# A change to a kernel

A Trainium2 kernel in raw Bass. Each change is traced through the code before it is run; then its result is given, and at the end why.

## The kernel

This version passes the check below.

~~~python
from contextlib import ExitStack
import concourse.bass as bass
from concourse import mybir
ALU = mybir.AluOpType
ACT = mybir.ActivationFunctionType
F32 = mybir.dt.float32
F32R = mybir.dt.float32r
AX_X = mybir.AxisListType.X
P = 128
EPS = 1e-5
PATCH, STRIDE = 16, 8
HEADS = 8
TOPK = 42
TAKEN = -2.0
def audio_tower(nc, x, tok_W, tok_b, w_qkv, w_out, b_out, w1, b1, w2, b2, router_w, router_b, out):
    B, T, D = x.shape
    E, _, H = w1.shape
    N = out.shape[1]
    M = N + 1
    HD = D // HEADS
    SCALE = float(HD) ** -0.5
    PAIRS = B // 2
    PN, PM = 2 * N, 2 * M
    TOK = B * N
    GP = 4
    GROUPS = PAIRS // GP
    GN = GP * PN
    TILES = TOK // P
    RT = -(-GN // P)
    rt_cols = [min(k * P, GN - P) for k in range(RT)]
    assert D == P and TOK % P == 0 and H == 2 * P and E * 2 == P and PATCH == 2 * STRIDE
    BLK = 512
    blocks = [(s, min(BLK, TOK - s)) for s in range(0, TOK, BLK)]
    NB = len(blocks)
    NG = NB // 2
    chunks = [(blocks[2 * c][0], blocks[2 * c][1] + blocks[2 * c + 1][1]) for c in range(NG)]
    HALVES = 2 * E
    DROP = E - TOPK
    ROUNDS = -(-DROP // 8)
    LASTDROP = DROP - 8 * (ROUNDS - 1)
    comb_dram = nc.dram_tensor("comb_scratch", (E, TOK), F32).ap()
    with ExitStack() as ctx:
        def sb(name, shape, dt=F32):
            return ctx.enter_context(nc.sbuf_tensor(name, shape, dt))
        def sem(name):
            return ctx.enter_context(nc.semaphore(name))
        ps = ctx.enter_context(nc.psum_tensor("ps", [P, 8, BLK], F32))
        ident = sb("ident", [P, P])
        ones_mean = sb("ones_mean", [P, P])
        ones_row = sb("ones_row", [1, P])
        centring = sb("centring", [P, P])
        eps_cols = sb("eps_cols", [P, GP])
        ones_sq = sb("ones_sq", [P, P])
        head_mask = sb("head_mask", [P, HEADS])
        parity_mask = sb("parity_mask", [PN, 2, HD])
        W_raw = sb("W_raw", [P, D * PATCH])
        bias_cols = sb("bias_cols", [P, 2])
        wqkv_sb = sb("wqkv_sb", [P, 3 * D])
        wout_sb = sb("wout_sb", [P, D])
        rw_sb = sb("rw_sb", [P, E])
        rb_sb = sb("rb_sb", [1, E])
        b1_raw = sb("b1_raw", [P, P])
        b1T = sb("b1T", [P, HALVES])
        b2_sb = sb("b2_sb", [E, D])
        b1_col = sb("b1_col", [P, 4, 1])
        zeros2 = sb("zeros2", [P, 4])
        pool_tick = sb("pool_tick", [P, 1])
        hT = sb("hT", [P, TOK])
        xn = sb("xn", [P, TOK])[:, :]
        combT_sb = sb("combT_sb", [E, TOK])
        inv = sb("inv", [P, 2, GP])
        minus_half = sb("minus_half", [P, GP])
        dve_tick = sb("dve_tick", [P, 1])
        q_st = sb("q_st", [P, 2, 2, 64])
        x_st = sb("x_st", [P, 2, 2, 2, N])
        gbuf = sb("gbuf", [P, 2, TOK])
        cbuf = sb("cbuf", [P, 2, TOK])
        SLOT = max(TOK, STRIDE * GP * PM)
        parts_hi = sb("parts_hi", [P, 2 * SLOT], F32R)
        parts_lo = sb("parts_lo", [P, 2 * SLOT], F32R)
        g_hi = parts_hi[:, 0:2 * TOK].rearrange("p (s n) -> p s n", s=2)
        g_lo = parts_lo[:, 0:2 * TOK].rearrange("p (s n) -> p s n", s=2)
        x_hi = sb("x_hi", [P, TOK], F32R)
        x_lo = sb("x_lo", [P, TOK], F32R)
        w_raw = sb("w_raw", [P, 2, 2 * H])
        w_hi = sb("w_hi", [P, 2, 2 * H], F32R)
        w_lo = sb("w_lo", [P, 2, 2 * H], F32R)
        gflat = gbuf[:, :, :].rearrange("p a b -> p (a b)")
        cflat = cbuf[:, :, :].rearrange("p a b -> p (a b)")
        xin = gflat[:, 0:GP * STRIDE * D].rearrange("p (a b) -> p a b", a=GP)
        XTN = STRIDE * GP * PM
        xT_hi = parts_hi[:, 0:2 * XTN].rearrange("p (s r a m) -> p s r a m", s=2, r=STRIDE, a=GP)
        xT_lo = parts_lo[:, 0:2 * XTN].rearrange("p (s r a m) -> p s r a m", s=2, r=STRIDE, a=GP)
        WT_hi = x_hi[:, 0:PATCH * P].rearrange("p (f e) -> p f e", f=PATCH)
        WT_lo = x_lo[:, 0:PATCH * P].rearrange("p (f e) -> p f e", f=PATCH)
        xc, sq, diag = (cflat[:, k * GN:(k + 1) * GN] for k in range(3))
        at = [0]
        def carve(cols):
            at[0] += cols
            return cflat[:, at[0] - cols:at[0]]
        k_blk = carve(4 * HEADS * N).rearrange("p (s b h n) -> p s b h n", s=2, b=2, h=HEADS)
        v_blk = carve(8 * D).rearrange("p (s b d) -> p s b d", s=4, b=2)
        prob = carve(4 * HEADS * N).rearrange("p (s h n) -> p s h n", s=4, h=HEADS)
        pT = carve(8 * P).rearrange("p (s c n) -> p s c n", s=2, c=4)
        assert at[0] <= 2 * TOK
        o_st = gflat[:, 0:2 * PN].rearrange("p (s n) -> p s n", s=2)
        smax = gflat[:, 320:320 + 2 * HEADS].rearrange("p (s h) -> p s h", s=2)
        ssum = gflat[:, 352:352 + 2 * HEADS].rearrange("p (s h) -> p s h", s=2)
        xc2, sq2, diag2 = (gflat[:, TOK + k * GN:TOK + (k + 1) * GN] for k in range(3))
        xg = gflat[:, TOK + 3 * GN:TOK + 4 * GN]
        GW = RT * E
        comb = W_raw[:, 0:GROUPS * GW]
        rflat = sb("rflat", [P, 3 * GW + 12 * RT])
        rp, rs, re = (rflat[:, k * GW:(k + 1) * GW].rearrange("p (t e) -> p t e", e=E) for k in range(3))
        rw = 3 * GW
        rtop = rflat[:, rw:rw + 8 * RT].rearrange("p (t k) -> p t k", k=8)
        rmax, rinv, rneg, rsum = (rflat[:, rw + (8 + k) * RT:rw + (9 + k) * RT] for k in range(4))
        combT = combT_sb[:, :]
        yT = gflat[:, 0:TOK]
        y_st = cflat[:, 0:TOK].rearrange("p (t d) -> p t d", d=D)
        s_const = sem("s_const")
        s_bias = sem("s_bias")
        s_small = sem("s_small")
        s_wraw = sem("s_wraw")
        s_wt = sem("s_wt")
        s_wt_hi = sem("s_wt_hi")
        s_wt_lo = sem("s_wt_lo")
        s_xzero = sem("s_xzero")
        s_xin = [sem(f"s_xin{p}") for p in range(GP)]
        s_xt = sem("s_xt")
        s_xt_hi = sem("s_xt_hi")
        s_xt_lo = sem("s_xt_lo")
        s_tok = sem("s_tok")
        s_tok_out = sem("s_tok_out")
        ln = {k: sem(f"s_ln_{k}") for k in ("xc", "sq", "var", "ve", "inv", "diag", "wide", "xn")}
        at_s = {k: sem(f"s_at_{k}") for k in ("xst", "qk", "q", "k", "vm", "s", "mx", "sub", "exp", "sum", "rec", "p", "t", "pt", "o",
                                              "ost", "pr", "res", "zero")}
        r_s = {k: sem(f"s_r_{k}") for k in ("xh", "xl", "lg", "dve", "sub", "act", "neg", "inv", "ex", "cw", "t", "ct", "b2")}
        s_dram = [sem(f"s_dram{c}") for c in range(3)]
        s_b1t = sem("s_b1t")
        s_b1 = sem("s_b1")
        w_loaded = [sem(f"w_loaded{s}") for s in range(2)]
        c_loaded = [sem(f"c_loaded{s}") for s in range(2)]
        c_first = [[sem(f"c_first{e}{c}") for c in range(3)] for e in range(2)]
        s_acc = sem("s_acc")
        w_split = sem("w_split")
        s_tick = sem("s_tick")
        s_centring = sem("s_centring")
        b1_ready = sem("b1_ready")
        w_hi_done = sem("w_hi_done")
        up_done = sem("up_done")
        gelu_done = sem("gelu_done")
        mul_done = sem("mul_done")
        hi_done = sem("hi_done")
        lo_done = sem("lo_done")
        down_done = sem("down_done")
        s_y = sem("s_y")
        s_yt = sem("s_yt")
        s_yst = sem("s_yst")
        s_out = sem("s_out")
        LAG = 5
        def runs(t, lag):
            return t is None or lag <= t < PAIRS + lag
        def turns(eng, attend, norm, route, finish=lambda i, q, t=None: None):
            for t in range(3 * GP):
                attend(t, t % 4, t)
                if t >= 2 * GP:
                    norm(0, GROUPS, t % 4)
                finish(t, t % 4, t)
            with eng.Fori(3, GROUPS) as j:
                for q in range(4):
                    attend(4 * j + q, q)
                    norm(j - 2, GROUPS + j - 2, q)
                    route(j - 3, q)
                    finish(4 * j + q, q)
            for t in range(PAIRS, PAIRS + 2 * GP):
                attend(t, t % 4, t)
                norm(t // 4 - 2, GROUPS + t // 4 - 2, t % 4)
                route(t // 4 - 3, t % 4)
                finish(t, t % 4, t)
        COMBINED = {PAIRS + 1: (0, 1), PAIRS + 2: (2, 3), PAIRS + 4: (4,), PAIRS + 5: (5,)}
        block = ctx.enter_context(nc.Block())
        OUT_TILES = [(t, min(t + 4, TILES)) for t in range(0, TILES, 4)]
        XT_STEPS = 2 * GP
        EX2 = E // 2 - 1
        @block.sync
        def _(sp):
            nc_ = sp
            nc_.dma_start(W_raw[:, :], tok_W).then_inc(s_wraw, 16)
            sp.wait_ge(s_xzero, 1)
            SPLIT = 32
            def frames(g, p):
                pair = g * GP + p
                rows = x[bass.ds(2 * pair, 2), 0:N * STRIDE, :].rearrange("b (m r) d -> m b (r d)", r=STRIDE)
                sp.dma_start(xin[0:2 * SPLIT, p, :], rows[0:SPLIT, :, :]).then_inc(s_xin[p], 16)
                sp.dma_start(xin[2 * SPLIT:PN, p, :], rows[SPLIT:N, :, :]).then_inc(s_xin[p], 16)
                rest = x[bass.ds(2 * pair, 2), N * STRIDE:T, :].rearrange("b r d -> b (r d)")
                sp.dma_start(xin[PN:PM, p, 0:(T - N * STRIDE) * D], rest).then_inc(s_xin[p], 16)
            for p in range(GP):
                frames(0, p)
            small = [(bias_cols[:, 0:1], tok_b.rearrange("(p a) -> p a", a=1)),
                     (bias_cols[:, 1:2], b_out.rearrange("(p a) -> p a", a=1)),
                     (wqkv_sb[:, :], w_qkv), (wout_sb[:, :], w_out), (rw_sb[:, :], router_w),
                     (rb_sb[:, :], router_b.rearrange("(a e) -> a e", a=1)),
                     (b1_raw[:, :], b1.rearrange("e (j h) -> (e j) h", j=2)), (b2_sb[:, :], b2)]
            for dst, src in small:
                sp.dma_start(dst, src).then_inc(s_small, 16)
            def weights(e, slot):
                sp.dma_start(w_raw[:, slot, 0:H], w1[bass.ds(e, 1), :, :].rearrange("a d h -> d (a h)")).then_inc(w_loaded[slot], 16)
                sp.dma_start(w_raw[:, slot, H:2 * H].rearrange("p (j d) -> p j d", j=2),
                             w2[bass.ds(e, 1), :, :].rearrange("a (j p) d -> p (a j) d", j=2)).then_inc(w_loaded[slot], 16)
            for e in range(2):
                weights(e, e)
            with sp.Fori(1, GROUPS) as g:
                for p in range(GP):
                    sp.wait_ge(s_xt, (g - 1) * XT_STEPS + 2 * p + 2)
                    frames(g, p)
            def combine(e, slot):
                sp.dma_start(cbuf[:, slot, :], comb_dram[bass.ds(e, 1), :].to_broadcast([P, TOK])).then_inc(c_loaded[slot], 16)
            for c, (s, n) in enumerate(chunks):
                sp.wait_ge(r_s["ct"], -(-(s + n) // GN))
                if c == 0:
                    sp.wait_ge(at_s["res"], PAIRS)
                sp.dma_start(comb_dram[:, s:s + n], combT[:, s:s + n]).then_inc(s_dram[c], 16)
                sp.wait_ge(s_dram[c], 16)
                for e in range(2):
                    sp.dma_start(cbuf[:, e, s:s + n], comb_dram[e:e + 1, s:s + n].to_broadcast([P, n])).then_inc(c_first[e][c], 16)
            with sp.Fori(0, EX2) as i:
                for slot in range(2):
                    sp.wait_ge(w_split, 2 * i + slot + 1)
                    weights(2 * i + 2 + slot, slot)
                    sp.wait_ge(mul_done, (2 * i + slot + 1) * 2 * NG)
                    combine(2 * i + 2 + slot, slot)
            rows = out.rearrange("b n d -> (b n) d").rearrange("(t p) d -> p t d", p=P)
            for c, (t0, t1) in enumerate(OUT_TILES):
                sp.wait_ge(s_yst, c + 1)
                sp.dma_start(rows[:, t0:t1, :], y_st[:, t0:t1, :]).then_inc(s_out, 16)
            sp.wait_ge(s_out, 16 * len(OUT_TILES))
        @block.gpsimd
        def _(pool):
            pool.memset(gflat[:, 0:GP * STRIDE * D], 0.0).then_inc(s_xzero, 1)
            pool.memset(pool_tick[:, :], 0.0).then_inc(s_tick, 1)
            pool.memset(ident[:, :], 0.0).then_inc(s_const, 1)
            pool.memset(ones_mean[:, :], 1.0 / D).then_inc(s_const, 1)
            pool.memset(ones_row[:, :], 1.0).then_inc(s_const, 1)
            pool.memset(eps_cols[:, :], EPS).then_inc(s_const, 1)
            pool.memset(minus_half[:, :], -0.5).then_inc(s_const, 1)
            pool.memset(ones_sq[:, :], 1.0).then_inc(s_const, 1)
            pool.memset(head_mask[:, :], 1.0).then_inc(s_const, 1)
            pool.memset(parity_mask[:, :, :], 1.0).then_inc(s_const, 1)
            pool.memset(zeros2[:, :], 0.0).then_inc(s_const, 1)
            pool.wait_ge(s_const, 9)
            pool.affine_select(out=ident[:, :], in_=ident[:, :], compare_op=ALU.not_equal, fill=1.0, base=0,
                               pattern=[[-1, P]], channel_multiplier=1).then_inc(s_const, 1)
            pool.affine_select(out=head_mask[:, :], in_=head_mask[:, :], compare_op=ALU.is_ge, fill=0.0, base=0,
                               pattern=[[-HD, HEADS]], channel_multiplier=1).then_inc(s_const, 1)
            pool.affine_select(out=parity_mask[:, 0, :], in_=parity_mask[:, 0, :], compare_op=ALU.is_ge, fill=0.0,
                               base=N - 1, pattern=[[0, HD]], channel_multiplier=-1).then_inc(s_const, 1)
            pool.affine_select(out=parity_mask[:, 1, :], in_=parity_mask[:, 1, :], compare_op=ALU.is_ge, fill=0.0,
                               base=-N, pattern=[[0, HD]], channel_multiplier=1).then_inc(s_const, 1)
            pool.wait_ge(s_const, 13)
            pool.affine_select(out=head_mask[:, :], in_=head_mask[:, :], compare_op=ALU.is_ge, fill=0.0, base=HD - 1,
                               pattern=[[HD, HEADS]], channel_multiplier=-1).then_inc(s_const, 1)
            pool.wait_ge(s_const, 14)
            def invert(n, a, dg):
                pool.wait_ge(ln["ve"], n + 1)
                pool.tensor_tensor(inv[0:PN, 1, :], inv[0:PN, 0, :], minus_half[0:PN, :], ALU.pow).then_inc(ln["inv"], 1)
                pool.wait_ge(ln["inv"], n + 1)
                pool.tensor_tensor(dg[0:PN, :].rearrange("p (a n) -> p a n", a=GP),
                                   ident[0:PN, 0:PN].rearrange("p (a n) -> p a n", a=1).to_broadcast([PN, GP, PN]),
                                   inv[0:PN, 1, :].rearrange("p (a n) -> p a n", n=1).to_broadcast([PN, GP, PN]),
                                   ALU.mult).then_inc(ln["diag"], 1)
            pool.memset(q_st[:, :, :, :], 0.0).then_inc(at_s["zero"], 1)
            def split(e, slot, use):
                first = isinstance(use, int)
                pool.wait_ge(w_loaded[slot], 32 * (use + 1))
                if not first:
                    pool.wait_ge(s_tick, e - 1)
                    pool.wait_ge(down_done, (e - 1) * 2 * NG)
                    pool.tensor_tensor(pool_tick[:, :], eps_cols[:, 0:1], eps_cols[:, 0:1], ALU.add).then_inc(s_tick, 1)
                pool.tensor_copy(w_hi[:, slot, :], w_raw[:, slot, :]).then_inc(w_hi_done, 1)
                pool.wait_ge(w_hi_done, e + 1)
                pool.tensor_tensor(w_lo[:, slot, :], w_raw[:, slot, :], w_hi[:, slot, :].bitcast(F32),
                                   ALU.subtract).then_inc(w_split, 1)
            for e in range(2):
                split(e, e, 0)
            with pool.Fori(0, GROUPS - 1) as g:
                invert(g, 0, diag)
            def stage(i, s):
                src = xn[:, bass.ds(i * PN, PN)].rearrange("p (n b) -> p b n", b=2)
                for c in range(2):
                    pool.tensor_copy(x_st[:, s, :, c, :], src).then_inc(at_s["xst"], 1)
            pool.wait_ge(ln["xn"], 1)
            for i in range(2):
                stage(i, i)
            invert(GROUPS - 1, 0, diag)
            pool.wait_ge(ln["xn"], GROUPS)
            def attend(i, q, t=None):
                if runs(t, 0) and (t is None or t >= 2):
                    pool.wait_ge(at_s["qk"], i - 1)
                    stage(i, q % 2)
                if runs(t, 3):
                    pool.wait_ge(at_s["rec"], i - 2)
                    s = (q - 3) % 4
                    pool.tensor_tensor(prob[:, s, :, :], prob[:, s, :, :],
                                       ssum[:, s % 2, :].rearrange("p (h a) -> p h a", a=1).to_broadcast([P, HEADS, N]),
                                       ALU.mult).then_inc(at_s["p"], 1)
            def norm(g, n, q):
                if q == 3:
                    invert(n, 1, diag2)
            def route(g, q):
                if q == 1:
                    pool.wait_ge(r_s["xh"], g + 1)
                    cols = bass.ds(g * GN, GN)
                    pool.tensor_tensor(x_lo[:, cols], xg, x_hi[:, cols].bitcast(F32), ALU.subtract).then_inc(r_s["xl"], 1)
            turns(pool, attend, norm, route)
            route(GROUPS - 1, 1)
            with pool.Fori(0, EX2) as i:
                for slot in range(2):
                    split(2 * i + 2 + slot, slot, i + 1)
        @block.tensor
        def _(pe):
            pe.wait_ge(s_const, 14)
            pe.wait_ge(s_wraw, 16)
            Wv = W_raw[:, :].rearrange("e (d f) -> e f d", f=PATCH)
            for f in range(PATCH):
                mm = pe.transpose(ps[:, 4 + f // 4, f % 4 * P:(f % 4 + 1) * P], Wv[:, f, :], ident[:, :])
                if f % 4 == 3:
                    mm.then_inc(s_wt, 1)
            def transpose_frames(g, k, first):
                p, half = k // 2, k % 2
                if half == 0:
                    pe.wait_ge(s_xin[p], 48 * (g + 1))
                if not (first and k < 4):
                    pe.wait_ge(s_xt_lo, g * XT_STEPS + k - 3)
                for c in range(4):
                    r = 4 * half + c
                    mm = pe.transpose(ps[:, k % 4, c * PM:(c + 1) * PM], xin[0:PM, p, r * D:(r + 1) * D],
                                      ident[0:PM, 0:PM])
                mm.then_inc(s_xt, 1)
            def embed(g, f, slot):
                r, s = f % STRIDE, f // STRIDE
                hi = xT_hi[:, slot, r, :, 2 * s:2 * s + PN]
                lo = xT_lo[:, slot, r, :, 2 * s:2 * s + PN]
                o = ps[:, 4 + slot, 0:GN]
                pe.matmul(o, WT_hi[:, f, :], lo, start=(f == 0), stop=False)
                pe.matmul(o, WT_lo[:, f, :], hi, start=False, stop=False)
                mm = pe.matmul(o, WT_hi[:, f, :], hi, start=False, stop=(f == PATCH - 1))
                if f == PATCH - 1:
                    mm.then_inc(s_tok, 1)
            def centre(g, n):
                if not (isinstance(n, int) and n == 0):
                    pe.wait_ge(ln["xn"], n)
                pe.matmul(ps[:, 7, 0:GN], centring[:, :], hT[:, bass.ds(g * GN, GN)],
                          start=True, stop=True).then_inc(ln["xc"], 1)
            def variance(n, squares):
                pe.wait_ge(ln["sq"], n + 1)
                for a in range(GP):
                    mm = pe.matmul(ps[0:PN, 7, GN + 2 * a:GN + 2 * a + 1], squares[:, a * PN:(a + 1) * PN], ones_mean[:, 0:1],
                                   start=True, stop=True)
                mm.then_inc(ln["var"], 1)
            def spread(n, dg):
                pe.wait_ge(ln["diag"], n + 1)
                pe.matmul(ps[:, 7, 0:GN], ones_sq[0:PN, :], dg[0:PN, :], start=True, stop=True).then_inc(ln["wide"], 1)
            def tokens(g, slot, last=False, first=False):
                pe.wait_ge(s_xt_lo, (g + 1) * XT_STEPS)
                for k in range(XT_STEPS):
                    if not last:
                        transpose_frames(g + 1, k, False)
                    for f in range(2 * k, 2 * k + 2):
                        embed(g, f, slot)
                    if k == 0 and not first:
                        pe.wait_ge(s_tok_out, g)
                        centre(g - 1, g - 1)
                    if k == 3 and not first:
                        variance(g - 1, sq)
                    if k == 6 and not first:
                        spread(g - 1, diag)
            for k in range(XT_STEPS):
                transpose_frames(0, k, True)
            pe.wait_ge(s_wt_lo, 4)
            pe.wait_ge(s_centring, 1)
            tokens(0, 0, first=True)
            tokens(1, 1)
            tokens(2, 0)
            with pe.Fori(1, GROUPS // 2 - 1) as j:
                tokens(2 * j + 1, 1)
                tokens(2 * j + 2, 0)
            tokens(GROUPS - 1, 1, last=True)
            pe.wait_ge(s_small, 16 * 8)
            def project_in(i, s, first):
                tok = xn[:, bass.ds(i * PN, PN)]
                if not first:
                    pe.wait_ge(at_s["k"], i - 1)
                pe.matmul(ps[:, s, 0:PN], wqkv_sb[:, 0:D], tok, start=True, stop=True)
                pe.matmul(ps[:, s, PN:2 * PN], wqkv_sb[:, D:2 * D], tok, start=True, stop=True)
                pe.wait_ge(at_s["xst"], 2 * i + 2)
                for b in range(2):
                    mm = pe.matmul(ps[0:PN, s, 2 * PN + b * D:2 * PN + (b + 1) * D], x_st[:, s, b, :, :],
                                   wqkv_sb[:, 2 * D:3 * D], start=True, stop=True)
                mm.then_inc(at_s["qk"], 1)
            pe.wait_ge(s_tok_out, GROUPS)
            centre(GROUPS - 1, GROUPS - 1)
            pe.transpose(ps[:, 6, 0:P], b1_raw[:, :], ident[:, :]).then_inc(s_b1t, 1)
            project_in(0, 0, True)
            variance(GROUPS - 1, sq)
            project_in(1, 1, True)
            spread(GROUPS - 1, diag)
            pe.wait_ge(ln["xn"], GROUPS)
            def scores(i, s, first):
                pe.wait_ge(at_s["k"], i + 1)
                if not first:
                    pe.wait_ge(at_s["sub"], i - 1)
                for b in range(2):
                    mm = pe.matmul(ps[64 * b:64 * b + 64, 2 + s, 0:HEADS * N], q_st[:, s, b, :], k_blk[:, s, b, :, :],
                                   start=True, stop=True)
                mm.then_inc(at_s["s"], 1)
            def flip(i, s4, first):
                pe.wait_ge(at_s["p"], i + 1)
                if not first:
                    pe.wait_ge(at_s["pt"], i)
                for c in range(4):
                    mm = pe.transpose(ps[0:PN, 4, c * P:(c + 1) * P], prob[:, s4, 2 * c:2 * c + 2, :], ident[:, :])
                mm.then_inc(at_s["t"], 1)
            def weigh(i, s, vs, first):
                pe.wait_ge(at_s["pt"], i + 1)
                if not first:
                    pe.wait_ge(at_s["ost"], i)
                for c in range(4):
                    for b in range(2):
                        rows = slice(32 * c, 32 * c + 32)
                        mm = pe.matmul(ps[rows, 5, b * N:(b + 1) * N], v_blk[0:PN, vs, b, rows],
                                       pT[0:PN, s, c, 64 * b:64 * b + N], start=True, stop=True)
                mm.then_inc(at_s["o"], 1)
            def project_out(i, s, first):
                pe.wait_ge(at_s["ost"], i + 1)
                if first:
                    pe.wait_ge(s_b1, 1)
                else:
                    pe.wait_ge(at_s["res"], i)
                pe.matmul(ps[:, 6, 0:PN], wout_sb[:, :], o_st[:, s, :], start=True, stop=True).then_inc(at_s["pr"], 1)
            def attend(i, q, t=None):
                if runs(t, 4):
                    weigh(i - 4, q % 2, q % 4, t == 4)
                if runs(t, 0) and (t is None or t >= 2):
                    project_in(i, q % 2, False)
                if runs(t, 1):
                    scores(i - 1, (q - 1) % 2, t in (1, 2))
                if runs(t, 3):
                    flip(i - 3, (q - 3) % 4, t == 3)
                if runs(t, 5):
                    project_out(i - 5, (q - 5) % 2, t == 5)
            def norm(g, n, q):
                if q == 1:
                    pe.wait_ge(at_s["res"], GP * (g + 1))
                    if not (isinstance(g, int) and g == 0):
                        pe.wait_ge(r_s["sub"], g)
                    centre(g, n)
                if q == 2:
                    variance(n, sq2)
                if q == 3:
                    spread(n, diag2)
            def route(g, q):
                if q == 0:
                    pe.wait_ge(ln["xn"], GROUPS + g + 1)
                    pe.matmul(ps[:, 7, 0:RT * E], ones_row[:, :], rb_sb[:, :].rearrange("p (a e) -> p a e", a=1)
                              .to_broadcast([1, RT, E]), start=True, stop=False, skip_group_check=True)
                    for k, at_col in enumerate(rt_cols):
                        mm = pe.matmul(ps[:, 7, k * E:(k + 1) * E], xg[:, at_col:at_col + P], rw_sb[:, :],
                                       start=False, stop=(k == RT - 1), skip_group_check=True)
                    mm.then_inc(r_s["lg"], 1)
            def combine(g, bank):
                pe.wait_ge(r_s["cw"], g + 1)
                for k, at_col in enumerate(rt_cols):
                    mm = pe.transpose(ps[0:E, bank, at_col:at_col + P], comb[:, (g * RT + k) * E:(g * RT + k + 1) * E],
                                      ident[:, :])
                mm.then_inc(r_s["t"], 1)
            def finish(i, q, t=None):
                if t == PAIRS + 1:
                    pe.wait_ge(at_s["k"], PAIRS)
                if t == PAIRS + 2:
                    pe.wait_ge(at_s["sub"], PAIRS)
                if t == PAIRS + 4:
                    pe.wait_ge(at_s["pt"], PAIRS)
                if t == PAIRS + 5:
                    pe.wait_ge(at_s["ost"], PAIRS)
                for g in COMBINED.get(t, ()):
                    combine(g, g)
            turns(pe, attend, norm, route, finish)
            route(GROUPS - 1, 0)
            def up(k0, t, w, free):
                s, n = blocks[t]
                slot, j = w
                if free:
                    pe.wait_ge(gelu_done, k0 + t - 1)
                cols = slice(j * P, (j + 1) * P)
                o = ps[:, 6 + t % 2, 0:n]
                pe.matmul(o, w_hi[:, slot, cols], x_lo[:, s:s + n], start=True, stop=False)
                pe.matmul(o, w_lo[:, slot, cols], x_hi[:, s:s + n], start=False, stop=False)
                pe.matmul(o, w_hi[:, slot, cols], x_hi[:, s:s + n], start=False, stop=True).then_inc(up_done, 1)
            def down(m0, t, w, gs, last=False):
                s, n = blocks[t]
                slot, j = w
                if t % 2 == 0:
                    pe.wait_ge(lo_done, m0 + t // 2 + 1)
                cols = slice(H + j * P, H + (j + 1) * P)
                o = ps[:, t, 0:n]
                pe.matmul(o, w_hi[:, slot, cols], g_lo[:, gs, s:s + n], start=False, stop=False, skip_group_check=True)
                pe.matmul(o, w_lo[:, slot, cols], g_hi[:, gs, s:s + n], start=False, stop=False, skip_group_check=True)
                mm = pe.matmul(o, w_hi[:, slot, cols], g_hi[:, gs, s:s + n], start=False, stop=last, skip_group_check=True)
                if last:
                    mm.then_inc(s_acc, 1)
                elif t % 2 == 1:
                    mm.then_inc(down_done, 1)
            def step(n, q):
                for t in range(NB):
                    if t == 0 and q % 2 == 0:
                        pe.wait_ge(w_split, (n + 2) // 2 if isinstance(n, int) else n[1])
                    nn = n if isinstance(n, int) else n[0]
                    up(nn * NB, t, (q // 2, q % 2), True)
                    pq = (q - 1) % 4
                    down((nn - 1) * NG, t, (pq // 2, pq % 2), pq % 2)
            pe.wait_ge(w_split, 1)
            pe.wait_ge(r_s["sub"], GROUPS)
            pe.wait_ge(r_s["xl"], GROUPS)
            for j in range(2):
                for t in range(NB):
                    up(j * NB, t, (0, j), j or t >= 2)
            for g in range(NB, GROUPS):
                pe.wait_ge(gelu_done, NB + g - 1)
                combine(g, g)
            pe.wait_ge(r_s["ct"], GROUPS)
            for t, (s, n) in enumerate(blocks):
                mm = pe.matmul(ps[:, t, 0:n], b2_sb[:, :], combT[:, s:s + n], start=True, stop=False, skip_group_check=True)
            mm.then_inc(r_s["b2"], 1)
            for t in range(NB):
                down(0, t, (0, 0), 0)
            for n in range(2, 5):
                step(n, n % 4)
            with pe.Fori(1, EX2) as i:
                for q in range(4):
                    step((4 * i + 1 + q, 2 * i + (q + 3) // 2), (1 + q) % 4)
            for n in range(4 * EX2 + 1, HALVES):
                step(n, n % 4)
            for t in range(NB):
                down((HALVES - 1) * NG, t, (1, 1), 1, last=True)
            for c, (t0, t1) in enumerate(OUT_TILES):
                pe.wait_ge(s_y, -(-t1 * P // GN))
                if c >= 2:
                    pe.wait_ge(s_yst, c - 1)
                for t in range(t0, t1):
                    mm = pe.transpose(ps[:, 6 + c % 2, (t - t0) * P:(t - t0 + 1) * P], yT[:, t * P:(t + 1) * P], ident[:, :])
                mm.then_inc(s_yt, 1)
        @block.scalar
        def _(act):
            for c in range(4):
                act.wait_ge(s_wt, c + 1)
                act.activation(WT_hi[:, 4 * c:4 * c + 4, :], ps[:, 4 + c, :].rearrange("p (f e) -> p f e", f=4),
                               ACT.Copy).then_inc(s_wt_hi, 1)
            def frames_hi(g, k, slot):
                act.wait_ge(s_xt, g * XT_STEPS + k + 1)
                p, half = k // 2, k % 2
                act.activation(xT_hi[:, slot, 4 * half:4 * half + 4, p, :],
                               ps[:, k % 4, 0:4 * PM].rearrange("p (r m) -> p r m", r=4), ACT.Copy).then_inc(s_xt_hi, 1)
            def tokens_out(g, slot):
                act.wait_ge(s_tok, g + 1)
                act.activation(hT[:, bass.ds(g * GN, GN)], ps[:, 4 + slot, 0:GN], ACT.Identity,
                               bias=bias_cols[:, 0:1]).then_inc(s_tok_out, 1)
            def square(n, c, squares):
                act.wait_ge(ln["xc"], n + 1)
                act.activation(c, ps[:, 7, 0:GN], ACT.Copy)
                act.activation(squares, ps[:, 7, 0:GN], ACT.Square).then_inc(ln["sq"], 1)
            def tokens(g, slot, last=False, first=False):
                if not first:
                    tokens_out(g - 1, 1 - slot)
                for k in range(XT_STEPS):
                    if not last:
                        frames_hi(g + 1, k, 1 - slot)
                    if k == 2 and not first:
                        square(g - 1, xc, sq)
            for k in range(XT_STEPS):
                frames_hi(0, k, 0)
            act.wait_ge(s_small, 16 * 8)
            tokens(0, 0, first=True)
            with act.Fori(0, GROUPS // 2 - 1) as j:
                tokens(2 * j + 1, 1)
                tokens(2 * j + 2, 0)
            tokens(GROUPS - 1, 1, last=True)
            tokens_out(GROUPS - 1, 1)
            square(GROUPS - 1, xc, sq)
            act.wait_ge(s_b1t, 1)
            act.activation(b1T[:, :], ps[:, 6, 0:P], ACT.Copy).then_inc(s_b1, 1)
            act.wait_ge(at_s["zero"], 1)
            def attend(i, q, t=None):
                if runs(t, 0):
                    act.wait_ge(at_s["qk"], i + 1)
                    s = q % 2
                    act.activation(q_st[:, s, :, 0:N], ps[:, s, 0:PN].rearrange("p (n b) -> p b n", b=2),
                                   ACT.Copy, scale=SCALE)
                    src = ps[0:PN, s, 2 * PN:2 * PN + 2 * D].rearrange("p (c u d) -> p c u d", u=2, d=HD)
                    dst = v_blk[0:PN, q, :, :].rearrange("p b (c u d) -> p (b c) u d", u=2, d=HD)
                    for u in range(2):
                        op = act.activation(dst[:, :, u, :], src[:, :, u, :], ACT.Copy, scale=parity_mask[0:PN, u, 0:1])
                    op.then_inc(at_s["q"], 1)
                if runs(t, 2):
                    act.wait_ge(at_s["sub"], i - 1)
                    s = (q - 2) % 4
                    act.activation(prob[:, s, :, :], prob[:, s, :, :], ACT.Exp).then_inc(at_s["exp"], 1)
            def combine(g, bank):
                act.wait_ge(r_s["t"], g + 1)
                act.activation(combT[:, g * GN:(g + 1) * GN], ps[0:E, bank, 0:GN], ACT.Copy).then_inc(r_s["ct"], 1)
            def finish(i, q, t=None):
                if runs(t, 4):
                    act.wait_ge(at_s["o"], i - 3)
                    act.activation(o_st[:, q % 2, :].rearrange("p (n b) -> p b n", b=2),
                                   ps[:, 5, 0:PN].rearrange("p (b n) -> p b n", b=2), ACT.Copy).then_inc(at_s["ost"], 1)
                if runs(t, 3):
                    act.wait_ge(at_s["t"], i - 2)
                    act.activation(pT[0:PN, (q - 3) % 2, :, :], ps[0:PN, 4, :].rearrange("p (c n) -> p c n", c=4),
                                   ACT.Copy).then_inc(at_s["pt"], 1)
                for g in COMBINED.get(t, ()):
                    combine(g, g)
            def norm(g, n, q):
                if q == 2:
                    square(n, xc2, sq2)
            def route(g, q):
                if q == 1:
                    act.wait_ge(r_s["sub"], g + 1)
                    act.activation(rp, rp, ACT.Exp).then_inc(r_s["act"], 1)
                    act.wait_ge(r_s["act"], g + 1)
                    act.activation(rs[:, :, ::-1], rp, ACT.Copy, scale=-1.0).then_inc(r_s["neg"], 1)
                    act.activation(x_hi[:, bass.ds(g * GN, GN)], xg, ACT.Copy).then_inc(r_s["xh"], 1)
                if q == 2:
                    act.wait_ge(r_s["inv"], g + 1)
                    for k in range(RT):
                        op = act.activation(re[:, k, :], rp[:, k, :], ACT.Exp, scale=rinv[:, k:k + 1], bias=rneg[:, k:k + 1])
                    op.then_inc(r_s["ex"], 1)
            turns(act, attend, norm, route, finish)
            for q in range(3):
                route(GROUPS - 1, q)
            def gelu(n, t, gs, b):
                s, m = blocks[t]
                act.wait_ge(up_done, n * NB + t + 1)
                act.activation(gbuf[:, gs, s:s + m], ps[:, 6 + t % 2, 0:m], ACT.Gelu,
                               bias=b1_col[:, b, :]).then_inc(gelu_done, 1)
            def high(m, c, gs, free):
                s, n = chunks[c]
                act.wait_ge(mul_done, m + 1)
                if free:
                    act.wait_ge(down_done, m + 1 - 2 * NG)
                act.activation(g_hi[:, gs, s:s + n], gbuf[:, gs, s:s + n], ACT.Copy).then_inc(hi_done, 1)
            def step(n, gs, first, early, q=None):
                b = n if q is None else q
                if b % 2 == 0:
                    act.wait_ge(b1_ready, n // 2 + 1 if q is None else 2 * i + q // 2 + 1)
                for c in range(NG):
                    if not early:
                        act.wait_ge(lo_done, (n - 2) * NG + c + 1)
                    gelu(n, 2 * c, gs, b)
                    gelu(n, 2 * c + 1, gs, b)
                    if c == 0:
                        if not first:
                            high(n * NG - 1, NG - 1, 1 - gs, b >= 3 or q is not None)
                    else:
                        high(n * NG + c - 1, c - 1, gs, not early)
            act.wait_ge(b1_ready, 1)
            for n in range(2):
                for t in range(NB):
                    gelu(n, t, n, n)
            for g in range(NB, GROUPS):
                combine(g, g)
            for c in range(NG):
                high(c, c, 0, False)
            for c in range(NG - 1):
                high(NG + c, c, 1, False)
            step(2, 0, False, False)
            step(3, 1, False, False)
            with act.Fori(1, HALVES // 4) as i:
                for q in range(4):
                    step(4 * i + q, q % 2, False, False, q)
            high(HALVES * NG - 1, NG - 1, 1, True)
            for c, (t0, t1) in enumerate(OUT_TILES):
                act.wait_ge(s_yt, c + 1)
                act.activation(y_st[:, t0:t1, :], ps[:, 6 + c % 2, 0:(t1 - t0) * P].rearrange("p (t d) -> p t d", d=D),
                               ACT.Copy).then_inc(s_yst, 1)
        @block.vector
        def _(dve):
            for c in range(4):
                dve.wait_ge(s_wt_hi, c + 1)
                dve.tensor_tensor(WT_lo[:, 4 * c:4 * c + 4, :], ps[:, 4 + c, :].rearrange("p (f e) -> p f e", f=4),
                                  WT_hi[:, 4 * c:4 * c + 4, :].bitcast(F32), ALU.subtract).then_inc(s_wt_lo, 1)
            def frames_lo(g, k, slot):
                dve.wait_ge(s_xt_hi, g * XT_STEPS + k + 1)
                p, half = k // 2, k % 2
                rows = slice(4 * half, 4 * half + 4)
                dve.tensor_tensor(xT_lo[:, slot, rows, p, :], ps[:, k % 4, 0:4 * PM].rearrange("p (r m) -> p r m", r=4),
                                  xT_hi[:, slot, rows, p, :].bitcast(F32), ALU.subtract).then_inc(s_xt_lo, 1)
            def plus_eps(n):
                dve.wait_ge(ln["var"], n + 1)
                dve.tensor_tensor(inv[0:PN, 0, :], ps[0:PN, 7, GN:GN + 2 * GP].rearrange("p (a b) -> p a b", b=2)[:, :, 0],
                                  eps_cols[0:PN, :], ALU.add).then_inc(ln["ve"], 1)
            def normal(dst, n, c):
                dve.wait_ge(ln["wide"], n + 1)
                dve.tensor_tensor(dst, c, ps[:, 7, 0:GN], ALU.mult).then_inc(ln["xn"], 1)
            def tokens(g, slot, last=False, first=False):
                for k in range(XT_STEPS):
                    if not last:
                        frames_lo(g + 1, k, 1 - slot)
                    if k == 4 and not first:
                        plus_eps(g - 1)
                    if k == 7 and not first:
                        normal(xn[:, bass.ds((g - 1) * GN, GN)], g - 1, xc)
            for k in range(XT_STEPS):
                frames_lo(0, k, 0)
            dve.wait_ge(s_const, 14)
            dve.tensor_tensor(centring[:, :], ident[:, :], ones_mean[:, :], ALU.subtract).then_inc(s_centring, 1)
            tokens(0, 0, first=True)
            with dve.Fori(0, GROUPS // 2 - 1) as j:
                tokens(2 * j + 1, 1)
                tokens(2 * j + 2, 0)
            tokens(GROUPS - 1, 1, last=True)
            plus_eps(GROUPS - 1)
            normal(xn[:, (GROUPS - 1) * GN:GROUPS * GN], GROUPS - 1, xc)
            dve.wait_ge(s_const, 14)
            dve.wait_ge(ln["xn"], GROUPS)
            def hidden_biases(e, slot):
                dve.tensor_tensor(b1_col[:, 2 * slot:2 * slot + 2, 0], b1T[:, bass.ds(2 * e, 2)], zeros2[:, 0:2],
                                  ALU.add).then_inc(b1_ready, 1)
            dve.wait_ge(s_b1, 1)
            hidden_biases(0, 0)
            def wide_heads(v):
                return v.rearrange("p (h a) -> p h a", a=1).to_broadcast([P, HEADS, N])
            def mask(i, s):
                dve.wait_ge(at_s["q"], i + 1)
                for b in range(2):
                    src = ps[:, s, PN:2 * PN].rearrange("p (n b) -> p b n", b=2)[:, b:b + 1, :]
                    op = dve.tensor_tensor(k_blk[:, s, b, :, :], src.to_broadcast([P, HEADS, N]),
                                           wide_heads(head_mask[:, :]), ALU.mult)
                op.then_inc(at_s["k"], 1)
            def shift(i, s, s4):
                sc = ps[:, 2 + s, 0:HEADS * N].rearrange("p (h n) -> p h n", h=HEADS)
                dve.wait_ge(at_s["s"], i + 1)
                dve.reduce_max(smax[:, s, :], sc, AX_X).then_inc(at_s["mx"], 1)
                dve.wait_ge(at_s["mx"], i + 1)
                dve.tensor_tensor(prob[:, s4, :, :], sc, wide_heads(smax[:, s, :]), ALU.subtract).then_inc(at_s["sub"], 1)
            def total(i, s, first):
                if not first:
                    dve.wait_ge(at_s["p"], i - 1)
                dve.wait_ge(at_s["exp"], i + 1)
                dve.reduce_sum(ssum[:, s % 2, :], prob[:, s, :, :], AX_X).then_inc(at_s["sum"], 1)
                dve.wait_ge(at_s["sum"], i + 1)
                dve.reciprocal(ssum[:, s % 2, :], ssum[:, s % 2, :]).then_inc(at_s["rec"], 1)
            def residual(i):
                dve.wait_ge(at_s["pr"], i + 1)
                own = hT[:, bass.ds(i * PN, PN)]
                dve.scalar_tensor_tensor(out=own, in0=ps[:, 6, 0:PN], scalar=bias_cols[:, 1:2], in1=own,
                                         op0=ALU.add, op1=ALU.add).then_inc(at_s["res"], 1)
            def attend(i, q, t=None):
                if runs(t, 0):
                    mask(i, q % 2)
                if runs(t, 1):
                    shift(i - 1, (q - 1) % 2, (q - 1) % 4)
                if runs(t, 2):
                    total(i - 2, (q - 2) % 4, t in (2, 3))
                if runs(t, 5):
                    residual(i - 5)
            def norm(g, n, q):
                if q == 2:
                    plus_eps(n)
                if q == 3:
                    if not (isinstance(g, int) and g == 0):
                        dve.wait_ge(r_s["xl"], g)
                    normal(xg, n, xc2)
            CHAIN = 2 * ROUNDS + 7
            def wide(v):
                return v.rearrange("p (t a) -> p t a", a=1).to_broadcast([P, RT, E])
            def chain(g, k, op, tick=False):
                op.then_inc(r_s["dve"], 1)
                dve.wait_ge(r_s["dve"], g * CHAIN + k)
                if tick:
                    dve.memset(dve_tick[:, :], 0.0)
            def search(g, rnd, k):
                for t in range(RT):
                    op = dve.max(rtop[:, t, :], rs[:, t, :])
                chain(g, k, op, rnd < ROUNDS - 1)
                if rnd == ROUNDS - 1:
                    k += 1
                    chain(g, k, dve.memset(rtop[:, :, LASTDROP:8], TAKEN), True)
                for t in range(RT):
                    op = dve.match_replace(rs[:, t, :], rtop[:, t, :], rs[:, t, :], TAKEN)
                chain(g, k + 1, op, rnd < ROUNDS - 1)
            def route(g, q):
                if q == 0:
                    scores = ps[:, 7, 0:RT * E].rearrange("p (t e) -> p t e", e=E)
                    dve.wait_ge(r_s["lg"], g + 1)
                    chain(g, 1, dve.reduce_max(rmax, scores, AX_X))
                    dve.tensor_tensor(rp, scores, wide(rmax), ALU.subtract).then_inc(r_s["sub"], 1)
                if q == 1:
                    dve.wait_ge(r_s["act"], g + 1)
                    chain(g, 2, dve.reduce_sum(rsum, rp, AX_X))
                    chain(g, 3, dve.reciprocal(rinv, rsum))
                    dve.wait_ge(r_s["neg"], g + 1)
                    dve.tensor_scalar(rneg, rinv, -1.0, None, ALU.mult).then_inc(r_s["inv"], 1)
                    search(g, 0, 4)
                if q == 2:
                    search(g, 1, 6)
                if q == 3:
                    search(g, 2, 8)
                    dve.wait_ge(r_s["ex"], g + 1)
                    chain(g, 11, dve.scalar_tensor_tensor(out=re, in0=rs[:, :, ::-1], scalar=TAKEN / 2 - 0.5, in1=re,
                                                          op0=ALU.is_gt, op1=ALU.mult))
                    chain(g, 12, dve.reduce_sum(rsum, re, AX_X))
                    chain(g, 13, dve.reciprocal(rsum, rsum))
                    dve.tensor_tensor(comb[:, bass.ds(g * GW, GW)].rearrange("p (t e) -> p t e", e=E), re, wide(rsum),
                                      ALU.mult).then_inc(r_s["cw"], 1)
            assert ROUNDS == 3
            turns(dve, attend, norm, route)
            for q in range(4):
                route(GROUPS - 1, q)
            def mul(m, c, gs, cs, loaded, first):
                s, n = chunks[c]
                if first:
                    dve.wait_ge(c_first[cs][c], 16)
                elif loaded is not None:
                    dve.wait_ge(c_loaded[cs], loaded)
                dve.wait_ge(gelu_done, 2 * m + 2)
                dve.tensor_tensor(gbuf[:, gs, s:s + n], gbuf[:, gs, s:s + n], cbuf[:, cs, s:s + n],
                                  ALU.mult).then_inc(mul_done, 1)
            def low(m, c, gs):
                s, n = chunks[c]
                dve.wait_ge(hi_done, m + 1)
                dve.tensor_tensor(g_lo[:, gs, s:s + n], gbuf[:, gs, s:s + n], g_hi[:, gs, s:s + n].bitcast(F32),
                                  ALU.subtract).then_inc(lo_done, 1)
            def step(n, q, loaded, first, e=None):
                for c in range(NG):
                    if c == 1 and q % 2 == 0 and e is not None:
                        hidden_biases(e + 1, 1 - q // 2)
                    mul(n * NG + c, c, q % 2, q // 2, loaded if c == 0 and q % 2 == 0 else None, loaded is None and q % 2 == 0)
                    if c:
                        low(n * NG + c - 1, c - 1, q % 2)
                    elif not first:
                        low(n * NG - 1, NG - 1, 1 - q % 2)
            for n in range(4):
                step(n, n, None, n == 0, n // 2)
            with dve.Fori(1, HALVES // 4 - 1) as i:
                for q in range(4):
                    step(4 * i + q, q, 16 * i, False, 2 * i + q // 2)
            for q in range(4):
                n = HALVES - 4 + q
                step(n, q, 16 * (n // 4), False, n // 2 if q < 2 else None)
            low(HALVES * NG - 1, NG - 1, 1)
            total = ps[:, 0:NB, :].rearrange("p b n -> p (b n)")
            for g in range(GROUPS):
                cols = slice(g * GN, (g + 1) * GN)
                dve.wait_ge(s_acc, (g + 1) * GN // BLK + 1 if g < GROUPS - 1 else NB)
                dve.tensor_tensor(yT[:, cols].rearrange("p (a b n) -> p a b n", a=GP, b=2),
                                  total[:, cols].rearrange("p (a n b) -> p a b n", a=GP, b=2),
                                  hT[:, cols].rearrange("p (a n b) -> p a b n", a=GP, b=2), ALU.add).then_inc(s_y, 1)
_INS = ["x", "L0_tok_W", "L0_tok_b", "L0_attn_w_qkv", "L0_attn_w_out", "L0_attn_b_out", "L0_ffn_w1", "L0_ffn_b1",
        "L0_ffn_w2", "L0_ffn_b2", "L0_ffn_router_w", "L0_ffn_router_b"]
def kernel(**inputs):
    import numpy as np
    import concourse.bacc as bacc
    from concourse.bass_utils import run_bass_kernel_spmd
    nc = bacc.Bacc("TRN2", target_bir_lowering=False, num_devices=1)
    arrays, args = {}, []
    for name in _INS:
        a = np.ascontiguousarray(inputs[name])
        arrays[f"in_{name}"] = a
        args.append(nc.dram_tensor(f"in_{name}", a.shape, mybir.dt.from_np(a.dtype), kind="ExternalInput").ap())
    clips, frames, width = arrays["in_x"].shape
    patches = -(-(frames - PATCH) // STRIDE) + 1
    y = nc.dram_tensor("out_y", (clips, patches, width), F32, kind="ExternalOutput").ap()
    audio_tower(nc, *args, y)
    r = run_bass_kernel_spmd(nc, [arrays], core_ids=[0])
    return r.results[0]["out_y"]
~~~

## The check

Each version is built for the chip and then run in the instruction-level simulator with its race detector on. The run must end, and the outputs must be finite and agree with the reference within bounds. A version can fail by a data race, a semaphore race, a deadlock, NaN or inf, wrong values, a read of memory that it has not written, or a refusal by the build. The simulator fills memory that was never written with NaN and refuses most reads of bytes that still belong to an earlier tile.

## Change 1, to the kernel above

~~~diff
--- before.py
+++ after.py
@@ -179,6 +179,7 @@
                 route(t // 4 - 3, t % 4)
                 finish(t, t % 4, t)
         COMBINED = {PAIRS + 1: (0, 1), PAIRS + 2: (2, 3), PAIRS + 4: (4,), PAIRS + 5: (5,)}
+        LAST_COMBINED = (0, 3)
         block = ctx.enter_context(nc.Block())
         OUT_TILES = [(t, min(t + 4, TILES)) for t in range(0, TILES, 4)]
         XT_STEPS = 2 * GP
@@ -523,12 +524,13 @@
             pe.wait_ge(w_split, 1)
             pe.wait_ge(r_s["sub"], GROUPS)
             pe.wait_ge(r_s["xl"], GROUPS)
+            pe.wait_ge(r_s["ct"], NB)
+            combine(GROUPS - 2, 0)
             for j in range(2):
                 for t in range(NB):
                     up(j * NB, t, (0, j), j or t >= 2)
-            for g in range(NB, GROUPS):
-                pe.wait_ge(gelu_done, NB + g - 1)
-                combine(g, g)
+                    if (j, t) == LAST_COMBINED:
+                        combine(GROUPS - 1, 1)
             pe.wait_ge(r_s["ct"], GROUPS)
             for t, (s, n) in enumerate(blocks):
                 mm = pe.matmul(ps[:, t, 0:n], b2_sb[:, :], combT[:, s:s + n], start=True, stop=False, skip_group_check=True)
@@ -664,11 +666,12 @@
                     else:
                         high(n * NG + c - 1, c - 1, gs, not early)
             act.wait_ge(b1_ready, 1)
+            combine(GROUPS - 2, 0)
             for n in range(2):
                 for t in range(NB):
                     gelu(n, t, n, n)
-            for g in range(NB, GROUPS):
-                combine(g, g)
+                    if (n, t) == LAST_COMBINED:
+                        combine(GROUPS - 1, 1)
             for c in range(NG):
                 high(c, c, 0, False)
             for c in range(NG - 1):
~~~

### Trace

1. The hunks, in order.
   - A constant `LAST_COMBINED = (0, 3)` is added beside `COMBINED`.
   - PE gains `pe.wait_ge(r_s["ct"], NB)` and `combine(GROUPS - 2, 0)` before the first `up`. It gains `combine(GROUPS - 1, 1)` after `up` with `(j, t) == (0, 3)`, and loses the loop that waited `gelu_done` and called `combine(g, g)`. This touches PSUM banks 0 and 1 (formerly 6 and 7), and semaphores `cw`, `t`, `ct` and `gelu_done`.
   - ACT gains `combine(GROUPS - 2, 0)` before the gelus and `combine(GROUPS - 1, 1)` after gelu (0, 3), and loses its trailing loop. This touches the same banks, `combT_sb`, `t` and `ct`.

2. Sizes. E = 64 and D = 128. Three entries each in `s_dram` and `c_first` imply NG = 3, hence NB = 6 and TOK in (2560, 3072].
   - `COMBINED` covers groups 0..5. `combine(5, 5)` at t = PAIRS+5 needs `cw` >= 6 from DVE `route(5, 3)`, which runs at t = 4*(5+3)+3 = 35. With GROUPS = 6, PAIRS would be 24 and PE would block by t = 29, so GROUPS is larger.
   - The token loops use `GROUPS // 2` and need an even number. GROUPS = 8 and PAIRS = 32 fit, with N even and up to 48. GROUPS = 10 would need N a multiple of 8 that is over 32 and at most 38, and none exists.
   - So groups 6 and 7 are exactly those the old loop `range(NB, GROUPS)` handled. With N = 48, GN = 384. Each of the 8 groups is combined once, in the order 0..7 on both engines.

3. Is bank 0 free when PE writes group 6?
   - Its last attention use is `project_in`, read by ACT (`q`) and DVE `mask` (`k`). PE waited `at_s["k"]` >= PAIRS at t = PAIRS+1, before `combine(0, 0)`.
   - The later use is combine(0, 0) itself, read by ACT, which then increments `ct`.
   - The new `pe.wait_ge(r_s["ct"], NB)` needs 6, so ACT has finished reading banks 0..5. Bank 1 (group 1, `ct` = 2) is covered by the same wait.
   - Both are closed by that line, and no other engine touches banks 0 and 1 until the down projection.

4. Can `ct` >= 6 be met by the wrong increment? Only ACT's `combine` increments it. ACT's seventh waits `r_s["t"]` >= 7, which PE raises only after passing this wait. The value is exactly 6 there.

5. Deadlock at the start. PE order after `route(7, 0)`: `w_split` 1, `sub` 8, `xl` 8, `ct` 6, then `combine(6, 0)` waiting `cw` >= 7.
   - ACT has already run `finish` combines 0..5 and `route(7, 0..2)`. `b1_ready` >= 1 came from `hidden_biases(0, 0)` before attention.
   - Pool's `route(7, 1)` needs `xh` 8, issued in ACT `route(7, 1)`. None of these waits for an `up` or a gelu.
   - `cw` 7 comes from DVE `route(6, 3)` at t = 39, the last turn, and `cw` 8 from `route(7, 3)` straight after. The latter needs `lg` 8, `act` 8, `neg` 8 and `ex` 8, all from instructions before the changed region.
   - PE then issues the six transposes of groups 6 and 7 with nothing circular.

6. Interleaving of PE and ACT, first trips.
   - PE: combine 6 (`t` = 7), up 0, up 1, up 2 (waits `gelu_done` >= 1), up 3 (waits >= 2), combine 7 (`t` = 8), up 4 (waits >= 3), up 5 (waits >= 4), up 6 (waits >= 5).
   - ACT: waits `t` 7, copies to `combT`, `ct` = 7; gelu 0..3 wait `up_done` 1..4; waits `t` 8, `ct` = 8; gelu 4 waits `up_done` 5.
   - up 4 needs gelu 2, which precedes ACT's combine 7. Up 5 needs gelu 3, also before it. ACT's combine 7 needs PE's combine 7, which precedes up 4. No cycle.

7. What went with the removed `pe.wait_ge(gelu_done, NB + g - 1)`, that is 11 and 12? Those protected banks 6 and 7 from the old combine. Did later code lean on them?
   - `pe.wait_ge(r_s["ct"], GROUPS)` now implies only four gelus.
   - The next writer of bank 6 is `step(2, 2)`: `up(12, 0, ...)` waits `gelu_done` >= 12+0-1 = 11, so gelu index 10, the last reader of bank 6, is done. For t = 1 it waits 12, covering bank 7.
   - Each up guards itself, so the suspicion closes on `pe.wait_ge(gelu_done, k0 + t - 1)`.

8. Banks 0..5 after the change. The `b2_sb` matmuls with start=True write bank 0 and bank 1 only after `pe.wait_ge(r_s["ct"], GROUPS)`, hence after ACT read groups 6 and 7.
   - Do stale bits from the new transposes matter? The PSUM page of the Trainium skill states that a first matmul clears the bits over the whole 2 KiB bank in the quadrants it writes. Each b2 matmul has `start=True` on all 128 partitions, so the transposes leave no trace in the sums.
   - Gelu reads of banks 6 and 7 may now overlap PE writes to banks 0..5. These are different banks.

9. `combT_sb` and the sync queue. At GN = 384, chunk 1 (columns 1024..2047) waits `ct` >= ceil(2048/384) = 6, and ACT's new early write of group 6 covers 2304..2687, so they are disjoint. For smaller GN the ceiling can rise (GN = 336 gives 7), so the read still waits for its own groups. Chunk 2 waits 8.
   - PE reads all of `combT` after `ct` 8.

10. `ct` = 8 now arrives before the last eight gelus, so chunk 2 reaches `cbuf` sooner. Does something rely on the old lateness?
   - The `cbuf` overlays `k_blk`, `v_blk`, `prob`, `pT` are dead once `at_s["res"]` = PAIRS, which sync waited at c == 0. `xc`, `sq` and `diag` ended before attention.
   - DVE `mul(2, 2, ...)` can run sooner but keeps `dve.wait_ge(gelu_done, 2 * m + 2)` = 6, so blocks 4 and 5 exist. For n = 1 the same wait gives 8, 10, 12.
   - `comb_dram` reads wait `s_dram[c]` 16.

11. ACT `high` after the gelus. DVE runs mul 0, mul 1, low 0 (needs `hi_done` 1), mul 2. ACT `high(0)` needs `mul_done` 1, `high(1)` needs 2, `high(2)` needs 3, which follows low 0. No cycle.
   - `hidden_biases(1, 1)` writes columns 2..3 of `b1_col`, while gelus of n = 0 and 1 read columns 0 and 1. `hidden_biases(2, 0)` comes after mul(6), which waits `gelu_done` 14. Closed.

12. `gbuf` overlays. Gelu n = 1 writes over `xg`, `sq2`, `diag2`. It follows `up_done` >= 7, and PE passed `xl` 8 first, while PE's own logits matmuls preceded it. Gelu n = 0 covers `smax`, `ssum`, `o_st`, whose readers finished before `res` = PAIRS, on which norm depended.
   - PE also reads `comb` in `W_raw`, written by DVE and ordered by `cw`. No later writer of it exists.

13. Names and legality. `LAST_COMBINED` is defined before the block bodies. Both `combine` functions take `(g, bank)` and were defined earlier in the same engine body. Operands have the same form as groups 0..5: fp32 out at partitions 0..63, read by ACT and written to SBUF.

14. Weighing. No fault was met. The riskiest new access is the transpose into bank 0 for group 6 while earlier readers may be active; `pe.wait_ge(r_s["ct"], NB)` closes it. The second is reuse of banks 6 and 7 without the removed waits, closed by the wait inside `up`. The forecast is a pass.

Verdict before the run: it passes the check (chance of passing: 94 in 100).

### Result

The version passed the check.

## Why change 1 passed

A near version deadlocked:

~~~text
DeadlockException: Deadlock detected!
simulate(): machine quiescent with 54 timeline(s) still parked — deadlock:
  core 0 I-1851: parked on SemWait { wait: SyncWait { sync_type: semaphore, id: 179, ant_name: Some("gelu_done"), wait_mode: sem_ge_imm, wait_value: Some(1), wait_reg: None }, receive_overhead_ns: 29 }
  core 0 I-1873: parked on Device
~~~

From that version to this one:

~~~diff
--- before.py
+++ after.py
@@ -525,10 +525,11 @@
             pe.wait_ge(r_s["sub"], GROUPS)
             pe.wait_ge(r_s["xl"], GROUPS)
+            pe.wait_ge(r_s["ct"], NB)
+            combine(GROUPS - 2, 0)
             for j in range(2):
                 for t in range(NB):
                     up(j * NB, t, (0, j), j or t >= 2)
-            for g in range(NB, GROUPS):
-                pe.wait_ge(gelu_done, NB + g - 1)
-                combine(g, g)
+                    if (j, t) == LAST_COMBINED:
+                        combine(GROUPS - 1, 1)
             pe.wait_ge(r_s["ct"], GROUPS)
             for t, (s, n) in enumerate(blocks):
~~~

The version holds because PE and ACT place the two remaining combines at matching points. ACT's `combine(GROUPS - 2, 0)` waits `r_s["t"]` >= 7 before its first gelu. PE's `combine(GROUPS - 2, 0)` raises that value before its first `up`. For the other, ACT stops after `gelu` (0, 3) and PE issues `combine(GROUPS - 1, 1)` after `up` (0, 3), which needs only `gelu_done` 2.

The near version kept PE's old loop after all the `up` calls while ACT already waited first. PE's first two `up` calls wait for nothing; the third waits `gelu_done` >= 0 + 2 - 1 = 1. No gelu can run, because ACT waits for a transpose that PE issues only after the ups. The message names exactly `gelu_done`, wait_value 1. DVE's first `mul` waits for 2, so 1 fits this `up`. I-1873, parked on Device, is not identified by the message.

The rule comes from the code: each queue is taken in order, so a wait must not stand ahead of what leads to its increment.

Moving the combines to banks 0 and 1 stays safe through `pe.wait_ge(r_s["ct"], NB)`: ACT has then read groups 0 to 5. On the old banks 6 and 7, `up` still guards itself with `pe.wait_ge(gelu_done, k0 + t - 1)`.

The trace in hindsight. The forecast was right. Step 6 decided it: it interleaves PE and ACT by value, and its first pair (combine 6 before up 0, gelu 0 after `t` 7) is what the near version breaks. Steps 3 and 7 close the bank reuse.

Recounted: the removed waits were 11 and 12; `up(12, ...)` waits 11, which covers gelu index 10, the last reader of bank 6; four gelus precede `ct` 8, leaving eight.

Step 2 infers GROUPS = 8 and merely takes N = 48, because the input shapes are not printed. It does not test 12 groups; the old `combine(g, g)` within eight banks excludes them. The pass settles the ordering doubts of steps 9 to 12 for the simulator only; the chip was not run.

To carry over. When a handshake is moved earlier on one in-order engine queue, move its partner on the other queue to a matching point, and run both queues by hand with semaphore values through the first trips. When the move drops a wait or changes PSUM banks, name the wait that now guards each bank's next writer.
